# A change to a kernel

A Trainium2 kernel in raw Bass. Each change is traced through the code before it is run; then its result is given, and at the end why.

## The inputs

From the reference program:

~~~python
kernel_name = 'mk_vit_tower_d1_tok_img512_r4_66f744'
~~~

The reference program's inputs, by name, type and shape:

~~~text
x: float32 [64, 3, 112, 112]
L0_tok_W_patch: float32 [768, 128]
L0_tok_b_patch: float32 [128]
L0_tok_pos_embed: float32 [1, 49, 128]
L0_tok_W_coord: float32 [128, 8]
L0_tok_b_coord: float32 [8]
L0_tok_W_spinor: float32 [128, 4]
L0_tok_b_spinor: float32 [4]
L0_tok_W_embed: float32 [8, 128]
L0_tok_b_embed: float32 [128]
L0_tok_ln_gamma: float32 [128]
L0_tok_ln_beta: float32 [128]
L0_tok_W_out: float32 [128, 128]
L0_tok_b_out: float32 [128]
L0_attn_W: float32 [384, 128]
L0_attn_b: float32 [384]
L0_ffn_router_w: float32 [128, 4]
L0_ffn_router_b: float32 [4]
L0_ffn_enc_w1: float32 [4, 128, 256]
L0_ffn_enc_b1: float32 [4, 256]
L0_ffn_enc_w2: float32 [4, 256, 256]
L0_ffn_enc_b2: float32 [4, 256]
L0_ffn_enc_g: float32 [4, 256]
L0_ffn_enc_beta: float32 [4, 256]
L0_ffn_attn_in_w: float32 [4, 256, 768]
L0_ffn_attn_in_b: float32 [4, 768]
L0_ffn_attn_out_w: float32 [4, 256, 256]
L0_ffn_attn_out_b: float32 [4, 256]
L0_ffn_lstm_wi_f: float32 [4, 256, 1024]
L0_ffn_lstm_wh_f: float32 [4, 256, 1024]
L0_ffn_lstm_b_f: float32 [4, 1024]
L0_ffn_lstm_wi_b: float32 [4, 256, 1024]
L0_ffn_lstm_wh_b: float32 [4, 256, 1024]
L0_ffn_lstm_b_b: float32 [4, 1024]
L0_ffn_sig_w1: float32 [4, 512, 256]
L0_ffn_sig_b1: float32 [4, 256]
L0_ffn_sig_w2: float32 [4, 256, 256]
L0_ffn_sig_b2: float32 [4, 256]
L0_ffn_tan_w1: float32 [4, 512, 256]
L0_ffn_tan_b1: float32 [4, 256]
L0_ffn_tan_w2: float32 [4, 256, 256]
L0_ffn_tan_b2: float32 [4, 256]
L0_ffn_dec_w1: float32 [4, 256, 256]
L0_ffn_dec_b1: float32 [4, 256]
L0_ffn_dec_w2: float32 [4, 256, 128]
L0_ffn_dec_b2: float32 [4, 128]
L0_ffn_dec_g: float32 [4, 128]
L0_ffn_dec_beta: float32 [4, 128]
~~~

## The kernel

This version passes the check below. Parts that the changes do not touch are left out, as marked.

~~~python
from contextlib import ExitStack
import numpy as np
import concourse.bass as bass
from concourse import mybir
ALU = mybir.AluOpType
ACT = mybir.ActivationFunctionType
AX = mybir.AxisListType
F32 = mybir.dt.float32
BF16 = mybir.dt.bfloat16
P = 128
NB = 64
T = 49
N = NB * T
BC = 8
CH = BC * T
NCH = N // CH
# ... lines 17 to 22 stand in the diff
DF = 256
NH = 16
DH = DF // NH
TP = 64
# ... lines 27 to 31 left out
ENC_COLS = [("w1", 256), ("w2", 512), ("aiw", 1536), ("aow", 512), ("b1", 2), ("b2", 2), ("g", 2),
            ("beta", 2), ("bq", 2), ("bk", 2), ("bv", 2), ("bo", 2)]
DEC_COLS = [("sw1", 1024), ("tw1", 1024), ("sw2", 512), ("tw2", 512), ("dw1", 512), ("dw2", 256),
# ... lines 35 to 40 left out
    return sum(w for _, w in cols)
# ... lines 42 to 47 left out
class Steps:
    def __init__(self, sem, names):
        self.sem, self.names = sem, names.split()
        self.count = len(self.names)
    def before(self, it, shift=0):
        return it * self.count + (shift * self.count + 1)
    def after(self, it, name, shift=0):
        return it * self.count + (shift * self.count + self.names.index(name) + 2)
TOK_STEPS = ("embed addpos coord coordb sq2 proj man mul add mean center square var sqrt recip norm affine "
             "out store")
GRU_STEPS = ("mean center square var sqrt recip norm pre prebias preh hbias relu abs exp ln soft diff gates "
# ... lines 59 to 72 stand in the diff
        def sb(name, shape, dt=F32):
            return ctx.enter_context(nc.sbuf_tensor(name, shape, dt))
        def sem(name):
            return ctx.enter_context(nc.semaphore(name))
        memory = sb("memory", [P, 4 * N])
        hidden = sb("hidden", [P, 2 * N + 16])
        mixed = sb("mixed", [P, 2 * N])
# ... lines 80 to 83 left out
        lstm_sb = sb("lstm_sb", [P, LSTM_COLS])
        dec_sb = sb("dec_sb", [P, width(DEC_COLS)])
        const_sb = sb("const_sb", [P, width(CONST_COLS)])
        avg = sb("avg", [P, P])
        sel_sb = sb("sel_sb", [P, P])
# ... lines 89 to 97 stand in the diff
        enc = views(enc_sb, ENC_COLS)
        dec = views(dec_sb, DEC_COLS)
        tok = views(lstm_sb, TOK_COLS)
# ... lines 101 to 112 left out
        def bank(b, w=CH, rows=P):
            return ps[0:rows, b, 0:w]
        def two(b):
            return ps[:, b:b + 2, 0:CH]
        def tile(ap, m, w=CH):
            return ap[:, m * w:(m + 1) * w]
        def carve(base, start, *widths):
            got, at = [], start
            for w in widths:
                got.append(base[:, at:at + w])
                at += w
            return got, at
        def cols(i, s):
            return bass.ds(i * (STREAMS * CH) + s * CH, CH)
        patches_in, tokw_in, enc_in, lstm_in, lstmb_in, dec_in, saved = (
            sem(x) for x in ("patches_in", "tokw_in", "enc_in", "lstm_in", "lstmb_in", "dec_in", "saved"))
        clear, eps_set = sem("clear"), sem("eps_set")
        passed = sem("passed_pe"), sem("passed_pool")
        G = nc.gpsimd
# ... lines 132 to 134 left out
        en = [Steps(sem(f"enc_step{s}"), ENC_STEPS) for s in S4]
        ai = [Steps(sem(f"attin_step{s}"), IN_STEPS) for s in (0, 1)]
        ao = [Steps(sem(f"attout_step{s}"), OUT_STEPS) for s in (0, 1)]
        pr = [Steps(sem(f"pair_step{s}"), PAIR_STEPS) for s in (0, 1)]
        mk = [Steps(sem(f"mask_step{s}"), MASK_STEPS) for s in (0, 1)]
        su = [Steps(sem(f"sum_step{s}"), SUM_STEPS) for s in (0, 1)]
        de = [Steps(sem(f"dec_step{s}"), DEC_STEPS) for s in S4]
# ... lines 142 to 148 stand in the diff
        gates = sem("gates")
        v_cleared = sem("v_cleared")
        c_new, ig_new = sem("c_new"), sem("ig_new")
        c_tanh = sem("c_tanh")
        h_new = sem("h_new")
# ... lines 154 to 162 left out
        enc_space = [slots(memory, s * N, 2, 2, 1, 2) for s in S4]
        dec_space = [slots(base, start, 1, 1, 1, 2, 2)
                     for base, start in ((hidden, 0), (hidden, N), (mixed, 0), (mixed, N))]
        (km0, km1, prob0, prob1, pt0, pt1, rec0, rec1, hc0, hc1, vodd, mx0, mx1, ot0, ot1), att_end = carve(
            memory, 0, 1568, 1568, 1024, 1024, 784, 784, 196, 196, 2 * CH + 32, 2 * CH + 32, BC * 8 * 32, 16, 16, 2 * CH, 2 * CH)
        assert att_end <= 4 * N
        (qs0, qs1, ks0, ks1), _ = carve(dec_sb, 0, 2 * CH + 16, 2 * CH + 16, 2 * CH, 2 * CH)
# ... lines 170 to 172 left out
        rec = [rec0, rec1]
        mx = [mx0, mx1]
        vb = [v.rearrange("p (b h c) -> p b h c", b=BC, h=8) for v in (vbd[:, :], vodd)]
# ... lines 176 to 187 stand in the diff
            sp.dma_start(const_sb[:, :], consts).then_inc(tokw_in, 16)
            sp.dma_start(lstm_sb[:, 0:tw], tokw).then_inc(tokw_in, 16)
            sp.dma_start(wembed_sb, wembed).then_inc(tokw_in, 16)
            sp.dma_start(bcoord_sb, bcoord).then_inc(tokw_in, 16)
            sp.dma_start(bspin_sb, bspin).then_inc(tokw_in, 16)
            sp.dma_start(rb_sb, rbias.partition_broadcast(P)).then_inc(tokw_in, 16)
            sp.dma_start(mem4, patches[:, 0:4, :]).then_inc(patches_in, 16)
            sp.dma_start(mix2, patches[:, 4:6, :]).then_inc(patches_in, 16)
            with sp.Fori(0, E) as e:
                for c in (0, 1):
                    sp.wait_ge(ao[c].sem, ao[c].before(e * LOOPS))
                sp.dma_start(enc_sb[:, :], encw[e]).then_inc(enc_in, 16)
                for s in S4:
# ... lines 201 to 209 stand in the diff
                sp.wait_ge(de[s].sem, de[s].before(E * ITERS))
            sp.dma_start(out, acc[:, :]).then_inc(saved, 16)
            sp.wait_ge(saved, 16)
        @block.tensor
        def _(pe):
            def mm(o, l, r, start=True, stop=True, **kw):
                return pe.matmul(o, l, r, start=start, stop=stop, **kw)
            def average(st, it, need, s, m, x, k):
                pe.wait_ge(st[s].sem, st[s].after(it, need))
                for j in range(k):
                    last = mm(bank(2 * s + m), avg[:, :], tile(x, j), j == 0, j == k - 1)
                last.then_inc(st[s].sem, 1)
            def product(st, s, w, stride, rhs, k, ms=(0, 1)):
                for m in ms:
                    for j in range(k):
                        last = mm(bank(2 * s + m), w[:, j * stride + m * P:j * stride + (m + 1) * P], rhs(j),
                                  j == 0, j == k - 1)
# ... lines 227 to 233 stand in the diff
                    product(tk, s, tok["wp"], P, lambda j: mem4[:, j, cols(i, s)] if j < 4 else mix2[:, j - 4, cols(i, s)],
                            KP, (0,))
                for s in S4:
# ... lines 237 to 239 left out
                    mm(bank(2 * s, rows=4), tok["ws"], raw).then_inc(tk[s].sem, 1)
# ... lines 241 to 250 left out
                    pe.wait_ge(tk[s].sem, tk[s].after(i, "affine"))
# ... lines 252 to 261 left out
                    pe.wait_ge(gr[s].sem, gr[s].after(i, "norm"))
# ... lines 263 to 267 left out
            with pe.Fori(0, ITERS) as i:
# ... lines 269 to 273 left out
                for need, k in (("norm", 0), ("bias", 2)):
                    for s in S4:
                        pe.wait_ge(fi[s].sem, fi[s].after(i, need))
                        mm(bank(2 * s), wrep[:, k, :], xn[:, cols(i, s)])
                        mm(bank(2 * s + 1), wrep[:, k + 1, :], xn[:, cols(i, s)]).then_inc(fi[s].sem, 1)
            for s in S4:
                pe.wait_ge(fi[s].sem, fi[s].before(ITERS))
            with pe.Fori(0, E) as e:
                pe.wait_ge(enc_in, e * 16 + 16)
# ... lines 283 to 300 stand in the diff
                            at = k * 3 * DF + w0 + m * P
                            last = mm(bank(6 + m), enc["aiw"][:, at:at + P], hc[c][:, k, 0:CH], k == 0, k == 1)
                    last.then_inc(st.sem, 1)
                def project_q(c, it, shift):
                    pe.wait_ge(ai[c].sem, ai[c].after(it, "copy", shift))
                    project(c, 0, ai[c])
                def project_k(c, it, shift):
                    pe.wait_ge(ai[c].sem, ai[c].after(it, "qevac", shift))
                    project(c, DF, ai[c])
                def project_v(c, it, shift):
                    pe.wait_ge(ai[c].sem, ai[c].after(it, "kevac", shift))
                    for p in range(4):
                        for k in (0, 1):
                            for h in (0, 1):
                                b0 = (2 * p + h) * T
                                last = mm(ps[64 * h:64 * h + 64, 6 + p // 2, (p % 2) * DF:(p % 2 + 1) * DF],
# ... lines 317 to 324 stand in the diff
                                      tile(ot[c], k), k == 0, k == 1)
                    last.then_inc(ao[c].sem, 1)
                def scores(u, pit, shift):
                    c, p, st, b = u // 4 % 2, u % 4, pr[u % 2], 3 * (u % 2)
                    pe.wait_ge(mk[u % 2].sem, mk[u % 2].after(pit, "maskp", shift))
                    pe.wait_ge(st.sem, st.before(pit, shift))
                    for m in (0, 1):
                        for h in (0, 1):
                            b0 = m * CH + (2 * p + h) * T
                            last = mm(ps[64 * h:64 * h + 64, b + m, 0:CH], qs[c][:, b0:b0 + TP],
# ... lines 335 to 344 left out
                def weigh(u, pit, shift):
                    c, p, st, b = u // 4 % 2, u % 4, su[u % 2], 3 * (u % 2) + 2
                    pe.wait_ge(pr[u % 2].sem, pr[u % 2].after(pit, "turned", shift))
                    pe.wait_ge(st.sem, st.before(pit, shift))
                    for m in (0, 1):
                        for h in (0, 1):
                            for q in range(4):
                                at = m * 2 * T + h * T
                                mm(ps[32 * q:32 * q + 32, b, at:at + T], vb[c][:, 2 * p + h, 4 * m + q, :],
                                   probT[u % 2][:, 4 * m + q, h * T:(h + 1) * T])
                    for q in range(4):
                        last = mm(ps[32 * q:32 * q + 32, b, 4 * T:8 * T], const["onesbd"], probT[u % 2][:, q::4, :])
                    last.then_inc(st.sem, 1)
                def slot(i, u, first, final):
                    c, p = u // 4, u % 4
                    cit, pit = e * LOOPS + i, e * (2 * SLOTS) + i * (SLOTS // 2)
# ... lines 361 to 373 stand in the diff
                        project_k(*nxt)
# ... lines 375 to 385 stand in the diff
                project_q(0, e * LOOPS, 0)
                project_k(0, e * LOOPS, 0)
                project_v(0, e * LOOPS, 0)
                for u in range(SLOTS):
                    slot(0, u, True, False)
                with pe.Fori(1, LOOPS - 1) as i:
                    for u in range(SLOTS):
                        slot(i, u, False, False)
                for u in range(SLOTS):
# ... lines 395 to 409 stand in the diff
                                last = mm(ps[64 * d:64 * d + 64, 2 * par + half, :], xs4[:, par, k, 64 * d:64 * d + 64],
                                          wl[:, 2 * d, k, half * 512:half * 512 + 512], False, False,
                                          skip_group_check=True)
                            if half == 1 and k == 0 and between:
                                between()
                    last.then_inc(z_in, 1)
                def step(t, par, last_step=False):
                    pe.wait_ge(h_kept, e * (T + 1) + t + 1)
                    for half in (0, 1):
                        for k in (0, 1):
                            for d in (0, 1):
                                last = mm(ps[64 * d:64 * d + 64, 2 * par + half, :], hT2[:, k, 64 * d:64 * d + 64],
# ... lines 422 to 434 left out
                with pe.Fori(0, T // 2) as i:
                    step(i * 2, 0)
                    step(i * 2 + 1, 1)
                step(T - 1, 0, last_step=True)
# ... lines 439 to 448 stand in the diff
                        product(de, s, dec["tw1"], DF, lambda j: mem4[:, j, cols(i, s)], 4)
                    for need, w, src in (("trelu", "sw2", 3), ("sig", "tw2", 4), ("gate", "dw1", 3)):
                        for s in S4:
                            pe.wait_ge(de[s].sem, de[s].after(it, need))
                            product(de, s, dec[w], DF, lambda j: tile(dec_space[s][src], j), 2)
                    for s in S4:
# ... lines 455 to 463 stand in the diff
        @block.vector
        def _(dve):
            V = nc.vector
            def ts(o, i, a, b, op0, op1=None):
                return V.tensor_scalar(o, i, a, b, op0, op1) if op1 else V.tensor_scalar(o, i, a, None, op0)
            def center(st, it, s, x, src, need="mean", b=0):
                dve.wait_ge(st[s].sem, st[s].after(it, need))
                V.tensor_tensor(x, src, bank(2 * s + b), ALU.subtract).then_inc(st[s].sem, 1)
            def recip(st, it, s, rs):
                dve.wait_ge(st[s].sem, st[s].after(it, "sqrt"))
                V.reciprocal(rs, rs).then_inc(st[s].sem, 1)
            def norm(st, it, s, x, rs, k, o=None):
                dve.wait_ge(st[s].sem, st[s].after(it, "recip"))
# ... lines 477 to 490 stand in the diff
            dve.wait_ge(tokw_in, 96)
# ... lines 492 to 498 stand in the diff
                    dve.wait_ge(tk[s].sem, tk[s].after(i, "embed"))
                    V.tensor_tensor(raw.rearrange("p (b t) -> p b t", t=T),
                                    bank(2 * s).rearrange("p (b t) -> p b t", t=T),
                                    tok["pos"].unsqueeze(1).broadcast_to([P, BC, T]), ALU.add).then_inc(tk[s].sem, 1)
# ... lines 503 to 554 left out
            with dve.Fori(0, ITERS) as i:
# ... lines 556 to 587 left out
                for s in S4:
                    x, rs, lo, m1 = fin_space[s]
                    dve.wait_ge(fi[s].sem, fi[s].after(i, "recw"))
                    for k in range(E):
                        r = 32 * k
                        last = V.tensor_tensor(routed[r:r + 1, cols(i, s)], lo[r:r + 1, k * CH:(k + 1) * CH],
# ... lines 594 to 606 stand in the diff
                        norm(en, it, s, enc_space[s][0], enc_space[s][2], 2)
                for s in S4:
                    dve.wait_ge(en[s].sem, en[s].before(e * ITERS, ITERS))
                def q_evac(c, it, shift):
                    dve.wait_ge(ai[c].sem, ai[c].after(it, "q", shift))
                    for m in (0, 1):
                        last = ts(tile(qs[c], m), bank(6 + m), enc["bq"][:, m:m + 1], DH ** -0.5, ALU.add, ALU.mult)
# ... lines 614 to 628 stand in the diff
                        dve.wait_ge(pr[u % 2].sem, pr[u % 2].after(pit, "scores", shift - 1))
                    if p == 0:
                        dve.wait_ge(ai[c].sem, ai[c].after(cit, "kevac", cshift))
                    kk = ks[c][:, 2 * p * T:2 * (p + 1) * T].rearrange("p (b t) -> p b t", b=2)
                    V.tensor_tensor(masked[u % 2][:, 0, :, :, :], kk.unsqueeze(2).broadcast_to([P, 2, 8, T]),
                                    const["mask"].unsqueeze(1).unsqueeze(3).broadcast_to([P, 2, 8, T]),
                                    ALU.mult).then_inc(mk[u % 2].sem, 1)
                def finish_pair(u, pit, shift):
                    c, p, st, b = u // 4 % 2, u % 4, su[u % 2], 3 * (u % 2) + 2
                    dve.wait_ge(st.sem, st.after(pit, "pv", shift))
                    V.reciprocal(rec[u % 2], ps[:, b, 4 * T:8 * T]).then_inc(st.sem, 1)
                    dve.wait_ge(st.sem, st.after(pit, "recip", shift))
# ... lines 641 to 652 stand in the diff
                    has_next = not (final and c == 1)
                    sc = two(b).rearrange("p m (h t) -> p m h t", t=T)
                    mx3 = mx[u % 2].rearrange("p (m h) -> p m h", m=2)
                    if not (final and u == SLOTS - 1):
                        mask((u + 1) % SLOTS, cit, (u + 1) // SLOTS, pit, None if first and u == 0 else (u + 1) // 2)
                    dve.wait_ge(st.sem, st.after(pit, "scores", u // 2))
                    V.tensor_reduce(mx3, sc, AX.X, ALU.max).then_inc(st.sem, 1)
                    dve.wait_ge(st.sem, st.after(pit, "max", u // 2))
                    V.tensor_tensor(prob[u % 2][:, :, 0:T].rearrange("p (m h) t -> p m h t", m=2), sc,
# ... lines 662 to 673 stand in the diff
                q_evac(0, e * LOOPS, 0)
                mask(0, e * LOOPS, 0, None, None)
                dve.wait_ge(v_cleared, e + 1)
                v_evac(0, e * LOOPS, 0)
                for u in range(SLOTS):
                    slot(0, u, True, False)
                with dve.Fori(1, LOOPS - 1) as i:
                    for u in range(SLOTS):
                        slot(i, u, False, False)
# ... lines 683 to 707 stand in the diff
                    dve.wait_ge(gates, k * 3 + 1)
                    V.tensor_tensor(cell[:, :], cell[:, :], gate[:, DF:2 * DF], ALU.mult).then_inc(c_new, 1)
                    dve.wait_ge(gates, k * 3 + 2)
                    V.tensor_tensor(gate[:, 0:DF], gate[:, 0:DF], gate[:, 2 * DF:3 * DF], ALU.mult).then_inc(ig_new, 1)
                    dve.wait_ge(c_new, k * 2 + 1)
                    dve.wait_ge(ig_new, k + 1)
# ... lines 714 to 723 stand in the diff
                        x, sq, rs, a, b = dec_space[s]
# ... lines 725 to 735 stand in the diff
                        V.tensor_tensor(y, y, bank(2 * s + 1), ALU.mult).then_inc(de[s].sem, 1)
                    for s in S4:
                        y = dec_space[s][1]
                        dve.wait_ge(de[s].sem, de[s].after(it, "mulw"))
                        V.tensor_tensor(acc[:, cols(i, s)], acc[:, cols(i, s)], y, ALU.add).then_inc(de[s].sem, 1)
        @block.scalar
        def _(act):
            A = nc.scalar.activation
            ID = ACT.Identity
            def square(st, it, s, sq, x):
                act.wait_ge(st[s].sem, st[s].after(it, "center"))
                A(sq, x, ACT.Square).then_inc(st[s].sem, 1)
            def deviation(st, it, s, rs, m, scale=1.0):
                act.wait_ge(st[s].sem, st[s].after(it, "var"))
                A(rs, bank(2 * s + m), ACT.Sqrt, bias=eps[:, 0:1], scale=scale).then_inc(st[s].sem, 1)
            def evac(st, it, s, need, o, bias, func=ID):
                act.wait_ge(st[s].sem, st[s].after(it, need))
                for m in (0, 1):
                    last = A(tile(o, m), bank(2 * s + m), func, bias=bias[:, m:m + 1])
                last.then_inc(st[s].sem, 1)
# ... lines 756 to 770 left out
                    act.wait_ge(tk[s].sem, tk[s].after(i, "norm"))
# ... lines 772 to 774 left out
                    A(acc[:, cols(i, s)], bank(2 * s), ID, bias=tok["bo"]).then_inc(tk[s].sem, 1)
# ... lines 776 to 792 left out
                    act.wait_ge(gr[s].sem, gr[s].after(i, "relu"))
# ... lines 794 to 808 left out
            with act.Fori(0, ITERS) as i:
# ... lines 810 to 817 left out
                for s in S4:
                    lo = fin_space[s][2]
                    act.wait_ge(fi[s].sem, fi[s].after(i, "shift"))
                    A(lo, lo, ACT.Exp).then_inc(fi[s].sem, 1)
            with act.Fori(0, E) as e:
                with act.Fori(0, ITERS) as i:
                    it = e * ITERS + i
# ... lines 825 to 833 stand in the diff
                        act.wait_ge(en[s].sem, en[s].after(it, "norm"))
                        for m in (0, 1):
                            last = A(hid2[:, m, cols(i, s)], tile(enc_space[s][0], m), ID,
                                     bias=enc["beta"][:, m:m + 1], scale=enc["g"][:, m:m + 1])
                        last.then_inc(en[s].sem, 1)
                def k_evac(c, it, shift):
                    act.wait_ge(ai[c].sem, ai[c].after(it, "k", shift))
# ... lines 841 to 846 stand in the diff
                        last = A(mix2[:, m, bass.ds(chunk, CH)], bank(6 + m), ID, bias=enc["bo"][:, m:m + 1])
                    last.then_inc(ao[c].sem, 1)
                def slot(i, u, first, final):
                    c, p, st, b = u // 4, u % 4, pr[u % 2], 3 * (u % 2)
                    cit, pit = e * LOOPS + i, e * (2 * SLOTS) + i * (SLOTS // 2)
                    act.wait_ge(st.sem, st.after(pit, "shift", u // 2))
                    A(prob[u % 2][:, :, 0:T], prob[u % 2][:, :, 0:T], ACT.Exp).then_inc(st.sem, 1)
                    if p == 1 and not (first and c == 0):
# ... lines 855 to 865 stand in the diff
                    for u in range(SLOTS):
                        slot(i, u, False, False)
                for u in range(SLOTS):
                    slot(LOOPS - 1, u, False, True)
                store_out(1, e * LOOPS, LOOPS - 1, (NCH - 1) * CH)
                def lstm_step(t, par):
                    k = e * T + t
                    act.wait_ge(z_lo, k + 1)
                    A(gate[:, 0:2 * DF], ps[:, 2 * par, :], ACT.Sigmoid).then_inc(gates, 1)
                    act.wait_ge(z_hi, k + 1)
# ... lines 876 to 882 stand in the diff
                lstm_step(T - 1, 0)
                with act.Fori(0, ITERS) as i:
                    it = e * ITERS + i
                    for need, o, w, func in (("s1", 3, "sb1", ACT.Relu), ("t1", 4, "tb1", ACT.Relu),
                                             ("s2", 3, "sb2", ACT.Sigmoid), ("t2", 4, "tb2", ACT.Tanh),
                                             ("d1", 4, "db1", ACT.Relu)):
                        for s in S4:
# ... lines 890 to 900 stand in the diff
                          scale=dec["g"]).then_inc(de[s].sem, 1)
        @block.gpsimd
        def _(pool):
            G.memset(eps[:, :], EPS).then_inc(eps_set, 1)
            with pool.Fori(0, E) as e:
                def copy_chunk(c, it, shift, chunk):
                    pool.wait_ge(ai[c].sem, ai[c].before(it, shift))
                    held(pool)
                    for k in (0, 1):
                        last = G.tensor_copy(hc[c][:, k, :], hidden[:, bass.ds(chunk + k * N, CH + 16)])
# ... lines 911 to 952 left out
                with pool.Fori(0, T // 2 - 1) as i:
                    for par in (0, 1):
                        save(i * 2 + par)
                        pool.wait_ge(z_in, e * T + i * 2 + (par + 1))
                        held(pool)
                        turn(i * 2 + (par + 2), par)
                save(T - 3)
                pool.wait_ge(z_in, e * T + T - 2)
                held(pool)
# ... lines 962 to 968 stand in the diff
        if a.ndim == 2:
            a = a[:, :, None]
        e, r, w = a.shape
        parts.append(a.reshape(e, r // P, P, w).transpose(0, 2, 1, 3).reshape(e, P, -1))
    return np.ascontiguousarray(np.concatenate(parts, axis=2))
def kernel(**inputs):
# ... lines 975 to 988 left out
    consts = np.concatenate(
        [np.eye(P, dtype=f), np.kron(np.eye(8, dtype=f), np.ones((DH, 1), f)),
         np.kron(np.eye(2, dtype=f), np.ones((TP, DH), f))], axis=1)
    selw = np.zeros((E, P, P), f)
# ... lines 993 to 1003 stand in the diff
        "selw": selw, "encw": encw, "lstmw": lstmw, "lstmb": lstmb, "decw": decw,
    }
    arrays = {k: np.ascontiguousarray(v) for k, v in arrays.items()}
# ... lines 1007 to 1013 left out
~~~

## The check

Each version is built for the chip and then run in the instruction-level simulator with its race detector on. The run must end, and the outputs must be finite and agree with the reference within bounds. A version can fail by a data race, a semaphore race, a deadlock, NaN or inf, wrong values, a read of memory that it has not written, or a refusal by the build. The simulator fills memory that was never written with NaN and refuses most reads of bytes that still belong to an earlier tile.

## Change 1, to the kernel above

~~~diff
--- before.py
+++ after.py
@@ -17,6 +17,7 @@
 STREAMS = 4
 S4 = range(STREAMS)
 ITERS = NCH // STREAMS
+SPLIT_CHUNK = 4
 SLOTS = 8
 LOOPS = NCH // 2
 E = 4
@@ -59,14 +60,14 @@
              "gh ready")
 FIN_STEPS = ("mean center square var sqrt recip norm route bias route2 bias2 max1 max2 shift exp sum1 sum2 "
              "recw weight")
-ENC_STEPS = "w1 relu w2 bias mean center square var sqrt recip norm affine"
-IN_STEPS = "copy q qevac k kevac v vevac"
-OUT_STEPS = "addbv out store"
+ENC_STEPS = "w1 relu w2 square bias var sqrt recip norm affine"
+IN_STEPS = "copy q qevac k kevac v veven vodd"
+OUT_STEPS = "out store"
 MASK_STEPS = "maskv maskp"
 PAIR_STEPS = "scores max shift exp turn turned"
 SUM_STEPS = "pv recip norm"
-DEC_STEPS = ("s1 srelu t1 trelu s2 sig t2 tanh gate d1 drelu d2 bias mean center square var sqrt recip norm "
-             "affine route mulw add")
+DEC_STEPS = ("s1 srelu t1 trelu s2 sig t2 tanh gate d1 drelu d2 square var sqrt recip norm affine route "
+             "mulw add")
 def build(nc, patches, tokw, wembed, bcoord, bspin, rbias, consts, selw, encw, lstmw, lstmb, decw, out):
     ctx = ExitStack()
     with ctx:
@@ -89,9 +90,10 @@
         vbd = sb("vbd", [P, BC * 8 * 32])
         cell = sb("cell", [P, DF])
         hstep = sb("hstep", [P, DF])
-        tcell = sb("tcell", [P, DF])
         eps = sb("eps", [P, 1])
-        ones3 = sb("ones3", [P, TP], BF16)
+        ones_fb = sb("ones_fb", [P, 2, TP], BF16)
+        bias3 = sb("bias3", [P, 4 * DF], BF16)
+        rowsum = sb("rowsum", [P, 4])
         ps = ctx.enter_context(nc.psum_tensor("ps", [P, 8, 512], F32))
         const = views(const_sb, CONST_COLS)
         ident = const["ident"]
@@ -142,7 +144,12 @@
         scan = sem("scan")
         SCAN = 4
         bias_split = sem("bias_split")
-        SPLIT = 7
+        SPLIT = 6
+        bias_products = sem("bias_products")
+        enc_prep = sem("enc_prep")
+        dec_mean = sem("dec_mean")
+        dec_prep = sem("dec_prep")
+        PREP = 4
         x_turned = sem("x_turned")
         z_in = sem("z_in")
         z_lo, z_hi = sem("z_lo"), sem("z_hi")
@@ -176,12 +183,20 @@
         hc = [v.rearrange("p (k n) -> p k n", k=2) for v in (hc0, hc1)]
         qs, ks = (qs0, qs1), (ks0, ks1)
         ot = (ot0, ot1)
-        (b32, btmp, b3f, gate, xs, hT), _ = carve(hidden, 0, 2048, 1024, 1024, 1024, 512, 256)
+        (b32, btmp), _ = carve(mixed, SPLIT_CHUNK * CH, 4 * DF, 2 * DF)
         btmp = btmp.bitcast(BF16)
-        bias3 = b3f.bitcast(BF16)
+        (gate, xs, hT), _ = carve(hidden, 0, 4 * DF, 4 * P, DF)
         xs4 = xs.rearrange("p (r k c) -> p r k c", r=2, k=2)
         hT2 = hT.rearrange("p (k c) -> p k c", k=2)
         wl = lstm_sb[:, :].rearrange("p (w k n) -> p w k n", w=4, k=2)
+        def v_places(c, o, copy):
+            for half in (0, 1):
+                for h in (0, 1):
+                    src = ps[64 * h:64 * h + 64, 6 + half, :].rearrange(
+                        "p (b g o d) -> p b g o d", b=2, g=8, o=2)[:, :, :, o, :]
+                    last = copy(vb[c][64 * o:64 * o + 64, 4 * half + h:4 * half + h + 3:2, :,
+                                      DH * o:DH * (o + 1)], src)
+            return last
         block = ctx.enter_context(nc.Block())
         @block.sync
         def _(sp):
@@ -201,9 +216,11 @@
                     sp.wait_ge(fi[s].sem, fi[s].before(ITERS))
                 sp.wait_ge(h_saved, e * (2 * T) + 1)
                 sp.dma_start(lstm_sb[:, :], lstmw[e]).then_inc(lstm_in, 16)
+                for s in S4:
+                    sp.wait_ge(de[s].sem, de[s].before(e * ITERS))
+                sp.dma_start(b32, lstmb[e]).then_inc(lstmb_in, 16)
                 for c in (0, 1):
                     sp.wait_ge(ao[c].sem, ao[c].before((e + 1) * LOOPS))
-                sp.dma_start(b32, lstmb[e].partition_broadcast(P)).then_inc(lstmb_in, 16)
                 sp.dma_start(dec_sb[:, :], decw[e]).then_inc(dec_in, 16)
                 sp.dma_start(sel_sb[:, :], selw[e]).then_inc(dec_in, 16)
             for s in S4:
@@ -227,7 +244,7 @@
                 last.then_inc(st[s].sem, 1)
             pe.wait_ge(tokw_in, 96)
             pe.wait_ge(patches_in, 32)
-            pe.wait_ge(clear, 2)
+            pe.wait_ge(clear, 5)
             with pe.Fori(0, ITERS) as i:
                 for s in S4:
                     pe.wait_ge(tk[s].sem, tk[s].before(i))
@@ -283,18 +300,25 @@
                 for s in S4:
                     pe.wait_ge(de[s].sem, de[s].before(e * ITERS))
                 held(pe)
+                for k in (0, 1):
+                    mm(ps[:, 7, 0:1], avg[:, :], enc["b2"][:, k:k + 1], k == 0, k == 1)
+                for m in (0, 1):
+                    for k in (0, 1):
+                        last = mm(ps[:, 7, 2 + m:3 + m], enc["aow"][:, k * DF + m * P:k * DF + (m + 1) * P],
+                                  enc["bv"][:, k:k + 1], k == 0, k == 1)
+                last.then_inc(bias_products, 1)
                 with pe.Fori(0, ITERS) as i:
                     it = e * ITERS + i
                     for s in S4:
                         pe.wait_ge(en[s].sem, en[s].before(it))
+                        if s == 3:
+                            pe.wait_ge(enc_prep, e * PREP + PREP)
                         product(en, s, enc["w1"], 0, lambda j: xn[:, cols(i, s)], 1)
                     for s in S4:
                         pe.wait_ge(en[s].sem, en[s].after(it, "relu"))
                         product(en, s, enc["w2"], DF, lambda j: tile(enc_space[s][3], j), 2)
                     for s in S4:
-                        average(en, it, "bias", s, 0, enc_space[s][0], 2)
-                    for s in S4:
-                        average(en, it, "square", s, 1, enc_space[s][1], 2)
+                        average(en, it, "bias", s, 1, enc_space[s][1], 2)
                 def project(c, w0, st):
                     for m in (0, 1):
                         for k in (0, 1):
@@ -317,8 +341,9 @@
                                           hc[c][:, k, b0:b0 + TP],
                                           enc["aiw"][:, k * 3 * DF + 2 * DF:(k + 1) * 3 * DF], k == 0, k == 1)
                     last.then_inc(ai[c].sem, 1)
-                def project_out(c, it, shift):
-                    pe.wait_ge(ao[c].sem, ao[c].after(it, "addbv", shift))
+                def project_out(c, pit, pshift):
+                    for q in (0, 1):
+                        pe.wait_ge(su[q].sem, su[q].after(pit, "norm", pshift))
                     for m in (0, 1):
                         for k in (0, 1):
                             last = mm(bank(6 + m), enc["aow"][:, k * DF + m * P:k * DF + (m + 1) * P],
@@ -361,13 +386,15 @@
                     scores(u, pit, u // 2)
                     nxt = (1 - c, cit, c)
                     has_next = not (final and c == 1)
+                    if p == 0 and not (first and u == 0):
+                        weigh((u - 1) % SLOTS, pit, (u - 1) // 2)
                     if p == 0 and has_next:
-                        pe.wait_ge(ai[c].sem, ai[c].after(cit, "vevac"))
+                        pe.wait_ge(ai[c].sem, ai[c].after(cit, "vodd"))
                         project_q(*nxt)
                     if p == 1 and not (first and c == 0):
                         if has_next:
                             pe.wait_ge(ai[1 - c].sem, ai[1 - c].after(cit, "qevac", c))
-                        project_out(1 - c, cit, c - 1)
+                        project_out(1 - c, pit, u // 2 - 1)
                     if p == 2 and has_next:
                         if not (first and c == 0):
                             pe.wait_ge(ao[1 - c].sem, ao[1 - c].after(cit, "store", c - 1))
@@ -375,11 +402,11 @@
                     if p == 3 and has_next:
                         project_v(*nxt)
                     if u == 1:
-                        pe.wait_ge(ai[0].sem, ai[0].after(cit, "vevac"))
+                        pe.wait_ge(ai[0].sem, ai[0].after(cit, "vodd"))
                     if u == 5:
-                        pe.wait_ge(ai[1].sem, ai[1].after(cit, "vevac"))
-                    if not (first and u == 0):
-                        weigh((u - 1) % SLOTS, pit, (u - 1) // 2)
+                        pe.wait_ge(ai[1].sem, ai[1].after(cit, "vodd"))
+                    if p != 0:
+                        weigh(u - 1, pit, (u - 1) // 2)
                     turn_probs(u, pit, u // 2)
                 for s in S4:
                     pe.wait_ge(en[s].sem, en[s].before(e * ITERS, ITERS))
@@ -395,15 +422,15 @@
                     slot(LOOPS - 1, u, False, True)
                 weigh(SLOTS - 1, e * (2 * SLOTS), 2 * SLOTS - 1)
                 pe.wait_ge(ao[0].sem, ao[0].after(e * LOOPS, "store", LOOPS - 1))
-                project_out(1, e * LOOPS, LOOPS - 1)
+                project_out(1, e * (2 * SLOTS), 2 * SLOTS - 1)
                 pe.wait_ge(lstm_in, e * 16 + 16)
                 pe.wait_ge(bias_split, e * SPLIT + SPLIT)
                 def input_part(t, par, between=None):
                     pe.wait_ge(x_turned, e * T + t + 1)
                     for half in (0, 1):
                         for d in (0, 1):
-                            mm(ps[64 * d:64 * d + 64, 2 * par + half, :], ones3[:, :],
-                               bias3[:, d * 1024 + half * 512:d * 1024 + half * 512 + 512],
+                            mm(ps[64 * d:64 * d + 64, 2 * par + half, :], ones_fb[:, d, :],
+                               bias3[:, half * 512:half * 512 + 512],
                                True, False, skip_group_check=True)
                         for k in (0, 1):
                             for d in (0, 1):
@@ -439,10 +466,13 @@
                 pe.wait_ge(dec_in, e * 32 + 32)
                 pe.wait_ge(h_saved, e * (2 * T) + 2 * T + 1)
                 held(pe)
+                mm(ps[:, 7, 0:1], avg[:, :], dec["db2"]).then_inc(dec_mean, 1)
                 with pe.Fori(0, ITERS) as i:
                     it = e * ITERS + i
                     for s in S4:
                         pe.wait_ge(de[s].sem, de[s].before(it))
+                        if s == 3:
+                            pe.wait_ge(dec_prep, e * PREP + PREP)
                         product(de, s, dec["sw1"], DF, lambda j: mem4[:, j, cols(i, s)], 4)
                     for s in S4:
                         pe.wait_ge(de[s].sem, de[s].after(it, "srelu"))
@@ -455,9 +485,7 @@
                         pe.wait_ge(de[s].sem, de[s].after(it, "drelu"))
                         product(de, s, dec["dw2"], P, lambda j: tile(dec_space[s][4], j), 2, (0,))
                     for s in S4:
-                        average(de, it, "bias", s, 1, dec_space[s][0], 1)
-                    for s in S4:
-                        average(de, it, "square", s, 0, dec_space[s][1], 1)
+                        average(de, it, "square", s, 1, dec_space[s][1], 1)
                     for s in S4:
                         pe.wait_ge(de[s].sem, de[s].after(it, "affine"))
                         mm(bank(2 * s + 1), sel_sb[:, :], routed[:, cols(i, s)]).then_inc(de[s].sem, 1)
@@ -477,14 +505,27 @@
                 x3 = x.rearrange("p (k n) -> p k n", k=k)
                 V.tensor_tensor(x3 if o is None else o, x3, rs.unsqueeze(1).broadcast_to([P, k, CH]),
                                 ALU.mult).then_inc(st[s].sem, 1)
+            def centre(prep, e, w, wide):
+                w3 = w.rearrange("p (k n) -> p k n", k=2)
+                n = e * PREP
+                V.tensor_reduce(rowsum[:, 0:2], w3, AX.X, ALU.add).then_inc(prep, 1)
+                dve.wait_ge(prep, n + 1)
+                ts(rowsum[:, 2:4], rowsum[:, 0:2], 1.0 / wide, None, ALU.mult).then_inc(prep, 1)
+                dve.wait_ge(prep, n + 2)
+                V.tensor_tensor(w3, w3, rowsum[:, 2:4].unsqueeze(2).broadcast_to([P, 2, wide]),
+                                ALU.subtract).then_inc(prep, 1)
             V.memset(avg[:, :], 1.0 / P)
             V.memset(hidden[:, 2 * N:2 * N + 16], 0.0)
             V.memset(vbd[:, :], 0.0)
             V.memset(routed[:, :], 0.0)
-            V.memset(ones3[:, :], 0.0).then_inc(clear, 1)
+            V.memset(ones_fb[:, :, :], 0.0).then_inc(clear, 1)
             dve.wait_ge(clear, 1)
             for r in (0, 32, 64):
-                V.memset(ones3[r:r + 1, :], 1.0)
+                V.memset(ones_fb[r:r + 2, 1, :], 1.0)
+                V.memset(ones_fb[r:r + 1, 0, :], 1.0).then_inc(clear, 1)
+            dve.wait_ge(clear, 4)
+            for r in (0, 32, 64):
+                V.memset(ones_fb[r:r + 1, 1, :], 0.0)
             started = [st.sem for st in tk + gr + fi + en + ai + ao + pr + mk + su + de] + [h_saved]
             for c, first in enumerate(started):
                 V.memset(cell[:, c:c + 1], 0.0).then_inc(first, 1)
@@ -492,7 +533,7 @@
             V.memset(ones4, 1.0)
             V.tensor_copy(wrep, tok["wr"].unsqueeze(2).broadcast_to([P, E, P]))
             ts(tok["pos"], tok["pos"], tok["bp"], None, ALU.add).then_inc(clear, 1)
-            dve.wait_ge(clear, 2)
+            dve.wait_ge(clear, 5)
             with dve.Fori(0, ITERS) as i:
                 for s in S4:
                     raw = tok_space[s][3]
@@ -594,13 +635,20 @@
                                                x[r:r + 1, :], ALU.mult)
                     last.then_inc(fi[s].sem, 1)
             with dve.Fori(0, E) as e:
+                dve.wait_ge(enc_in, e * 16 + 16)
+                centre(enc_prep, e, enc["w2"], DF)
+                dve.wait_ge(bias_products, e + 1)
+                V.scalar_tensor_tensor(out=enc["b2"], in0=ps[:, 7, 0:1].broadcast_to([P, 2]), scalar=-0.5,
+                                       in1=enc["b2"], op0=ALU.mult, op1=ALU.add)
+                V.tensor_tensor(enc["bo"], enc["bo"], ps[:, 7, 2:4], ALU.add).then_inc(enc_prep, 1)
                 with dve.Fori(0, ITERS) as i:
                     it = e * ITERS + i
                     for s in S4:
-                        x3 = enc_space[s][0].rearrange("p (k n) -> p k n", k=2)
-                        dve.wait_ge(en[s].sem, en[s].after(it, "mean"))
-                        V.scalar_tensor_tensor(out=x3, in0=bank(2 * s).unsqueeze(1).broadcast_to([P, 2, CH]),
-                                               scalar=-0.5, in1=x3, op0=ALU.mult, op1=ALU.add).then_inc(en[s].sem, 1)
+                        dve.wait_ge(en[s].sem, en[s].after(it, "w2"))
+                        for m in (0, 1):
+                            last = ts(tile(enc_space[s][0], m), bank(2 * s + m), enc["b2"][:, m:m + 1], None,
+                                      ALU.add)
+                        last.then_inc(en[s].sem, 1)
                     for s in S4:
                         recip(en, it, s, enc_space[s][2])
                     for s in S4:
@@ -614,15 +662,7 @@
                     last.then_inc(ai[c].sem, 1)
                 def v_evac(c, it, shift):
                     dve.wait_ge(ai[c].sem, ai[c].after(it, "v", shift))
-                    for half in (0, 1):
-                        for h in (0, 1):
-                            for o in (0, 1):
-                                src = ps[64 * h:64 * h + 64, 6 + half, :].rearrange(
-                                    "p (b g o d) -> p b g o d", b=2, g=8, o=2)[:, :, :, o, :]
-                                last = V.tensor_copy(
-                                    vb[c][64 * o:64 * o + 64, 4 * half + h:4 * half + h + 3:2, :, DH * o:DH * (o + 1)],
-                                    src)
-                    last.then_inc(ai[c].sem, 1)
+                    v_places(c, 0, V.tensor_copy).then_inc(ai[c].sem, 1)
                 def mask(u, cit, cshift, pit, shift):
                     c, p = u // 4 % 2, u % 4
                     if shift is not None:
@@ -641,12 +681,22 @@
                     o = ot[c].rearrange("p (m n) -> p m n", m=2)[:, :, 2 * p * T:2 * (p + 1) * T]
                     V.tensor_tensor(o, ps[:, b, 0:4 * T].rearrange("p (m n) -> p m n", m=2),
                                     rec[u % 2].rearrange("p (m n) -> p m n", m=2), ALU.mult).then_inc(st.sem, 1)
-                def add_bv(c, pit, shift):
-                    for q in (0, 1):
-                        dve.wait_ge(su[q].sem, su[q].after(pit, "norm", shift))
-                    for m in (0, 1):
-                        last = ts(tile(ot[c], m), tile(ot[c], m), enc["bv"][:, m:m + 1], None, ALU.add)
-                    last.then_inc(ao[c].sem, 1)
+                def split_bias(step):
+                    if step == 0:
+                        dve.wait_ge(lstmb_in, e * 16 + 16)
+                    else:
+                        dve.wait_ge(bias_split, e * SPLIT + step)
+                    if step % 2 == 0:
+                        V.tensor_copy(btmp, b32).then_inc(bias_split, 1)
+                    else:
+                        r = 16 * (step - 1)
+                        V.tensor_copy(bias3[r:r + 32, :], btmp[r:r + 32, :])
+                        if step == 1:
+                            V.tensor_copy(bias3[96:128, :], btmp[96:128, :])
+                        if step < SPLIT - 1:
+                            V.tensor_tensor(b32, b32, btmp, ALU.subtract).then_inc(bias_split, 1)
+                        else:
+                            V.memset(cell[:, :], 0.0).then_inc(bias_split, 1)
                 def slot(i, u, first, final):
                     c, p, st, b = u // 4, u % 4, pr[u % 2], 3 * (u % 2)
                     cit, pit = e * LOOPS + i, e * (2 * SLOTS) + i * (SLOTS // 2)
@@ -662,12 +712,12 @@
                                     mx3.unsqueeze(3).broadcast_to([P, 2, 8, T]), ALU.subtract).then_inc(st.sem, 1)
                     if p == 0 and has_next:
                         q_evac(1 - c, cit, c)
+                    if p == 3 and has_next:
+                        v_evac(1 - c, cit, c)
                     if not (first and u == 0):
                         finish_pair((u - 1) % SLOTS, pit, (u - 1) // 2)
-                    if p == 0 and not (first and c == 0):
-                        add_bv(1 - c, pit, (u - 1) // 2)
-                    if p == 3 and has_next:
-                        v_evac(1 - c, cit, c)
+                    if first and 1 <= u <= SPLIT:
+                        split_bias(u - 1)
                 for c in (0, 1):
                     V.memset(prob[c][:, :, T:TP], 0.0)
                     V.memset(qs[c][:, 2 * CH:2 * CH + 16], 0.0)
@@ -683,25 +733,8 @@
                 for u in range(SLOTS):
                     slot(LOOPS - 1, u, False, True)
                 finish_pair(SLOTS - 1, e * (2 * SLOTS), 2 * SLOTS - 1)
-                add_bv(1, e * (2 * SLOTS), 2 * SLOTS - 1)
-                dve.wait_ge(lstmb_in, e * 16 + 16)
-                n = e * SPLIT
-                V.tensor_copy(btmp, b32).then_inc(bias_split, 1)
-                dve.wait_ge(bias_split, n + 1)
-                V.tensor_copy(bias3[0:32, :], btmp[0:32, :])
-                V.tensor_copy(bias3[96:128, :], btmp[96:128, :])
-                V.tensor_tensor(b32, b32, btmp, ALU.subtract).then_inc(bias_split, 1)
-                dve.wait_ge(bias_split, n + 2)
-                V.tensor_copy(btmp, b32).then_inc(bias_split, 1)
-                dve.wait_ge(bias_split, n + 3)
-                V.tensor_copy(bias3[32:64, :], btmp[32:64, :])
-                V.tensor_tensor(b32, b32, btmp, ALU.subtract).then_inc(bias_split, 1)
-                dve.wait_ge(bias_split, n + 4)
-                V.tensor_copy(btmp, b32).then_inc(bias_split, 1)
-                dve.wait_ge(bias_split, n + 5)
-                V.tensor_copy(bias3[64:96, :], btmp[64:96, :]).then_inc(bias_split, 1)
-                V.memset(cell[:, :], 0.0).then_inc(bias_split, 1)
-                dve.wait_ge(bias_split, n + SPLIT)
+                for c in (0, 1):
+                    dve.wait_ge(ai[c].sem, ai[c].before((e + 1) * LOOPS))
                 V.memset(hT, 0.0).then_inc(h_kept, 1)
                 with dve.Fori(0, T) as t:
                     k = e * T + t
@@ -714,10 +747,14 @@
                     V.tensor_tensor(cell[:, :], cell[:, :], gate[:, 0:DF], ALU.add).then_inc(c_new, 1)
                     dve.wait_ge(c_tanh, k + 1)
                     dve.wait_ge(gates, k * 3 + 3)
-                    V.tensor_tensor(hstep[:, :], gate[:, 3 * DF:], tcell[:, :], ALU.mult).then_inc(h_new, 1)
+                    V.tensor_tensor(hstep[:, :], gate[:, 3 * DF:], hstep[:, :], ALU.mult).then_inc(h_new, 1)
                     dve.wait_ge(h_turned, k + 1)
                     dve.wait_ge(h_saved, k * 2 + 1)
                     V.tensor_copy(hT, ps[:, 4, 0:DF]).then_inc(h_kept, 1)
+                dve.wait_ge(dec_in, e * 32 + 32)
+                centre(dec_prep, e, dec["dw2"], P)
+                dve.wait_ge(dec_mean, e + 1)
+                V.tensor_tensor(dec["db2"], dec["db2"], ps[:, 7, 0:1], ALU.subtract).then_inc(dec_prep, 1)
                 with dve.Fori(0, ITERS) as i:
                     it = e * ITERS + i
                     for s in S4:
@@ -725,11 +762,11 @@
                         dve.wait_ge(de[s].sem, de[s].after(it, "tanh"))
                         V.tensor_tensor(a, a, b, ALU.mult).then_inc(de[s].sem, 1)
                     for s in S4:
-                        center(de, it, s, dec_space[s][0], dec_space[s][0], b=1)
-                    for s in S4:
                         recip(de, it, s, dec_space[s][2])
                     for s in S4:
-                        norm(de, it, s, dec_space[s][0], dec_space[s][2], 1)
+                        dve.wait_ge(de[s].sem, de[s].after(it, "recip"))
+                        V.scalar_tensor_tensor(out=dec_space[s][0], in0=bank(2 * s), scalar=dec["db2"],
+                                               in1=dec_space[s][2], op0=ALU.add, op1=ALU.mult).then_inc(de[s].sem, 1)
                     for s in S4:
                         y = dec_space[s][1]
                         dve.wait_ge(de[s].sem, de[s].after(it, "route"))
@@ -825,9 +862,7 @@
                     for s in S4:
                         evac(en, it, s, "w1", enc_space[s][3], enc["b1"], ACT.Relu)
                     for s in S4:
-                        evac(en, it, s, "w2", enc_space[s][0], enc["b2"])
-                    for s in S4:
-                        square(en, it, s, enc_space[s][1], enc_space[s][0])
+                        evac(en, it, s, "w2", enc_space[s][1], enc["b2"], ACT.Square)
                     for s in S4:
                         deviation(en, it, s, enc_space[s][2], 1, scale=0.5)
                     for s in S4:
@@ -841,6 +876,9 @@
                     for m in (0, 1):
                         last = A(tile(ks[c], m), bank(6 + m), ID, bias=enc["bk"][:, m:m + 1])
                     last.then_inc(ai[c].sem, 1)
+                def v_evac(c, it, shift):
+                    act.wait_ge(ai[c].sem, ai[c].after(it, "v", shift))
+                    v_places(c, 1, lambda o, i: A(o, i, ACT.Copy)).then_inc(ai[c].sem, 1)
                 def store_out(c, it, shift, chunk):
                     act.wait_ge(ao[c].sem, ao[c].after(it, "out", shift))
                     for m in (0, 1):
@@ -855,11 +893,15 @@
                         store_out(1 - c, cit, c - 1, i * (2 * CH) + (c - 1) * CH)
                     if p == 2 and not (final and c == 1):
                         k_evac(1 - c, cit, c)
+                    if p == 3 and not (final and c == 1):
+                        v_evac(1 - c, cit, c)
                     act.wait_ge(st.sem, st.after(pit, "turn", u // 2))
                     src = ps[:, b:b + 2, :].rearrange("p m (hb t) -> p m hb t", t=TP)[:, :, :, 0:T]
                     A(probT[u % 2].rearrange("p (m h) (b t) -> p m (h b) t", m=2, b=2), src,
                       ACT.Copy).then_inc(st.sem, 1)
                 k_evac(0, e * LOOPS, 0)
+                act.wait_ge(v_cleared, e + 1)
+                v_evac(0, e * LOOPS, 0)
                 for u in range(SLOTS):
                     slot(0, u, True, False)
                 with act.Fori(1, LOOPS - 1) as i:
@@ -876,7 +918,7 @@
                     A(gate[:, 2 * DF:3 * DF], ps[:, 2 * par + 1, 0:DF], ACT.Tanh).then_inc(gates, 1)
                     A(gate[:, 3 * DF:], ps[:, 2 * par + 1, DF:], ACT.Sigmoid).then_inc(gates, 1)
                     act.wait_ge(c_new, k * 2 + 2)
-                    A(tcell[:, :], cell[:, :], ACT.Tanh).then_inc(c_tanh, 1)
+                    A(hstep[:, :], cell[:, :], ACT.Tanh).then_inc(c_tanh, 1)
                 with act.Fori(0, T // 2) as i:
                     lstm_step(i * 2, 0)
                     lstm_step(i * 2 + 1, 1)
@@ -890,11 +932,9 @@
                             evac(de, it, s, need, dec_space[s][o], dec[w], func)
                     for s in S4:
                         act.wait_ge(de[s].sem, de[s].after(it, "d2"))
-                        A(dec_space[s][0], bank(2 * s), ID, bias=dec["db2"]).then_inc(de[s].sem, 1)
-                    for s in S4:
-                        square(de, it, s, dec_space[s][1], dec_space[s][0])
-                    for s in S4:
-                        deviation(de, it, s, dec_space[s][2], 0)
+                        A(dec_space[s][1], bank(2 * s), ACT.Square, bias=dec["db2"]).then_inc(de[s].sem, 1)
+                    for s in S4:
+                        deviation(de, it, s, dec_space[s][2], 1)
                     for s in S4:
                         act.wait_ge(de[s].sem, de[s].after(it, "norm"))
                         A(dec_space[s][1], dec_space[s][0], ID, bias=dec["beta"],
@@ -962,7 +1002,7 @@
                 turn(T - 1, 0)
                 save(T - 2)
                 save(T - 1)
-def pack(inputs, names, rows):
+def pack(inputs, names):
     parts = []
     for name in names:
         a = np.asarray(inputs["L0_ffn_" + name])
@@ -993,11 +1033,12 @@
     for k in range(E):
         selw[k, 32 * k] = 1.0
     encw = pack(inputs, ["enc_w1", "enc_w2", "attn_in_w", "attn_out_w", "enc_b1", "enc_b2", "enc_g", "enc_beta",
-                         "attn_in_b", "attn_out_b"], 0)
+                         "attn_in_b", "attn_out_b"])
     decw = pack(inputs, ["sig_w1", "tan_w1", "sig_w2", "tan_w2", "dec_w1", "dec_w2", "sig_b1", "sig_b2", "tan_b1",
-                         "tan_b2", "dec_b1", "dec_b2", "dec_g", "dec_beta"], 0)
-    lstmw = pack(inputs, ["lstm_wi_f", "lstm_wh_f", "lstm_wi_b", "lstm_wh_b"], 0)
-    lstmb = np.concatenate([np.asarray(inputs["L0_ffn_lstm_b_f"]), np.asarray(inputs["L0_ffn_lstm_b_b"])], axis=1)
+                         "tan_b2", "dec_b1", "dec_b2", "dec_g", "dec_beta"])
+    lstmw = pack(inputs, ["lstm_wi_f", "lstm_wh_f", "lstm_wi_b", "lstm_wh_b"])
+    lstmb = np.stack([np.asarray(inputs["L0_ffn_lstm_b_f"]), np.asarray(inputs["L0_ffn_lstm_b_b"])], axis=1)
+    lstmb = np.tile(lstmb, (1, P // 2, 1))
     arrays = {
         "patches": patches, "tokw": tokw, "wembed": t["W_embed"], "bcoord": t["b_coord"][:, None],
         "bspin": t["b_spinor"][:, None], "rbias": np.asarray(inputs["L0_ffn_router_b"]), "consts": consts,
~~~

### Trace

1. Hunks in order.
- `SPLIT_CHUNK = 4`; step lists for `en`, `ai`, `ao` and `de` change.
- `tcell` and `ones3` go; `ones_fb`, `bias3` [P,1024] bf16 and `rowsum` arrive; new semaphores, `SPLIT = 6`, `PREP = 4`.
- `b32` and `btmp` are carved from `mixed`; `v_places` reads PSUM banks 6 and 7 and writes `vb`.
- SP: the `b32` DMA moves earlier. PE: `clear` 5, bias products in bank 7, `enc_prep` and `dec_prep` waits, `weigh` reordered, `project_out` waits on `su`.
- DVE: `centre`, the `ones_fb` memsets, encoder `bias`, `v_evac` with o=0, `split_bias`, `hstep` reuse, decoder norm.
- ACT: Square evacuation, `v_evac` with o=1, Tanh into `hstep`. Host: `lstmb` tiled to 128 rows.

2. `clear`. The increments are the zero memset (1), three `ones_fb[r:r + 1, 0, :]` memsets (2 to 4) and the `tok["pos"]` op (5). The waits for 4 and 5 agree. The last memsets zero `ones_fb[r:r + 1, 1, :]` behind `wait_ge(clear, 4)`, which leaves d=0 on rows 0, 32, 64 and d=1 on rows 1, 33, 65. The tiled `lstmb` has forward on even rows and backward on odd rows, so the layouts match. Start partitions are 0, 32 and 64.

3. Encoder steps, it=0. `names.index` gives w1=0, relu=1, w2=2, square=3, bias=4, and `after` adds 2. The semaphore starts at 1, then w1 makes 2, relu 3, w2 4. Two engines now wait on that same value:
- ACT: `evac(en, it, s, "w2", enc_space[s][1], enc["b2"], ACT.Square)` waits `after(it, "w2")` = 4 and reads `bank(2 * s + m)` for m = 0, 1 on 128 partitions.
- DVE: `dve.wait_ge(en[s].sem, en[s].after(it, "w2"))`, also 4, then `ts(tile(enc_space[s][0], m), bank(2 * s + m), ...)` reads the same banks and partitions.

Is either read ordered behind the other? The step list puts `bias` after `square` (value 5), but the DVE line names "w2". No other wait stands between them on either engine. For s=0 both are released by the one PE increment and both begin on bank 0. The Trainium skill, PSUM — Partial Sum Buffer, states that two engines on one bank and quadrant at once raise a collision error, ScalarE read against VectorE read included, and that colliding readers mostly get wrong data. This is an unordered PSUM bank conflict on the first encoder trip of e=0.

4. Counts behind step 3. ACT and DVE each add 1, giving 5 and 6 in either order. PE `average(en, it, "bias", ...)` waits for 6, which needs both increments, and writes bank 2s+1 only then. No line waits on 5. The remaining steps var 7, sqrt 8, recip 9, norm 10 and affine 11 equal `before(1)` = 11. The counting is unambiguous, so the fault is the bank, with no semaphore race here.

5. V evacuation. With q=3, qevac=4, k=5, kevac=6 and v=7, `after(it, "v")` = 7 is awaited by both `v_evac` functions. In `v_places` the source is `ps[64 * h:64 * h + 64, 6 + half, :]`, where `o` selects only columns. DVE (o=0) and ACT (o=1) walk half and h in the same order, so both read bank 6, partitions 0 to 63, first. The page cited in step 3 says disjoint columns of one bank and quadrant still collide. In the prologue DVE has `mask` ahead of it and ACT has `k_evac`; neither orders one `v_evac` after the other. PE waits `after(cit, "vodd")` = 9, which needs both. This is a second conflict of the same kind, met later. The writes go to partitions 0 to 63 and 64 to 127 of `vb`, which are disjoint.

6. Encoder preparation, e=0. `centre` raises `enc_prep` to 1, 2, 3 with waits between, and the `bo` add makes 4. Does anything hold the w2 matmul until `w2` is centred? PE waits `e * PREP + PREP` at s=3 of the w1 loop, before any w2 product, which closes it. The same wait keeps bank 7 from the s=3 product until DVE has read it. PE's read of `enc["b2"]` precedes DVE's write through `bias_products`. ACT reads `b2` after w2, hence after `enc_prep` = 4. DVE's own pointer read of `b2` follows its wait for w2. The two bank-7 groups run one after another: column 0 is complete before the next `start`, which clears bits and leaves data.

7. Arithmetic. `avg` is 1/128 over two k tiles, so column 0 holds twice the mean of `b2`, and `scalar=-0.5` removes the mean. Row-centring `w2` over DF outputs centres the product. Folding `aow`ᵀ·`bv` into `bo` holds because the softmax rows sum to 1. In the decoder `dw2` is 256 wide with k=2 and wide=128, and `db2` loses its 128-mean. The values agree.

8. `b32` in `mixed`. It starts at 4·392 = 1568 and runs to 2592, with `btmp` up to 3104, inside m=0 of `mix2` (0 to 3136), chunks 4 to 7. SP waits on `de.before(e * ITERS)` and `fi`, so earlier users are finished. `split_bias` runs at u=1 to 6 of i=0. Chunk 4 is stored at i=2, u=5, after `su` norms that DVE issues later than the split. Step 5 increments on the `cell` memset, behind the `bias3[64:96]` copy of `btmp`; the order of that read against the later ACT write rests on DVE program order plus later DVE increments. Six increments match `SPLIT`. r takes 0, 32, 64, and rows 96 to 127 are written at step 1, so all of `bias3` is filled.

9. `project_out` waits. With `pit` counting 4 per i: u=1 gives shift −1 (pairs 6 and 7 of the previous trip), u=5 gives shift 1 (pairs 2 and 3), and the tail gives 15. Pair 7's `weigh` is issued at u=0 and pair 3's at u=4, each before the wait, and DVE finishes them in those same slots. `ao` now counts out and store, 2 steps. In slot p=0, `weigh` precedes `project_q`, which DVE's `q_evac` needs; `weigh` waits on the previous `turned` and on norm of u−3, both issued in earlier slots. No cycle forms.

10. `hstep`. ACT's Tanh write at step k must follow the readers of step k−1. It waits `c_new`, which follows the gates, which follow `z_lo` from PE's `step`, which waits `h_kept`; that copy waits `h_turned` and `h_saved` at `k * 2 + 1`. The `save` body is left out, so which read that count covers is not printed.

11. Decoder. ACT Square reads bank 2s, PE writes 2s+1 after "square", and DVE reads bank 2s after "recip": one chain. `dec_prep` guards bank 7 at s=3 and precedes the `dw2` product. The scalar `dec["db2"]` and `in1` are SBUF and `in0` is the single PSUM input, which is legal.

12. Weighing. Counts, shapes and arithmetic close. SBUF grows by about 1.2 KiB net per partition, so a refusal for space is a minor risk. Two places leave ACT and DVE reading one PSUM bank with no order on any schedule: the encoder w2 banks (step 3, first) and banks 6 and 7 (step 5). The forecast is a PSUM bank conflict reported as a data race at the first encoder trip.

Verdict before the run: it fails with a data race (chance of passing: 17 in 100).

### Result

The version failed with a data race.

~~~text
PsumBankConflict: PSUM bank conflict (core 0): Activation READ(ps) and the earlier DVE READ(ps) both use PSUM bank 0, partitions 0-31, and nothing orders them: the earlier instruction is DVE instruction #274 and engine Activation is only synchronized with DVE instructions through #273.
Prior Instruction I-2934 : DVE TensorScalarPtr wait:S[enc_step0]>=R[DVE_tmp_2931] out=[dt.float32@memory_set:[[12544, 128], [1, 392]]] in=[dt.float32@ps_set:[[4096, 128], [1, 392]], dt.float32@enc_sb_set+2818:[[2832, 128], [1, 1]]] op0=AluOpType.add reverse0=False op1=AluOpType.bypass reverse1=False apply_transpose=False is_tensor_scalar_addr=False is_scalar_tensor_tensor=False is_tensor_tensor_scan=False negate_second_output=False 
Current Instruction I-3956 : ACT Activation wait:S[enc_step0]>=R[Activation_tmp_3953] out=[dt.float32@memory_set+784:[[12544, 128], [1, 392]]] in=[dt.float32@ps_set:[[4096, 128], [1, 392]], dt.float32@enc_sb_set+2818:[[2832, 128], [1, 1]], 1, 0] func=ActivationFunctionType.Square 
  F
~~~

## Trying a fix

Step 3 found this: on `enc_step0`, DVE's `TensorScalarPtr` (I-2934, instruction #274) and ACT's Square (I-3956) read bank 0, partitions 0-31; ACT is synchronized only through #273. DVE must wait for "square". Step 5's banks 6 and 7 need the same order: ACT behind "veven".

~~~diff
--- before.py
+++ after.py
@@ -645,5 +645,5 @@
                     it = e * ITERS + i
                     for s in S4:
-                        dve.wait_ge(en[s].sem, en[s].after(it, "w2"))
+                        dve.wait_ge(en[s].sem, en[s].after(it, "square"))
                         for m in (0, 1):
                             last = ts(tile(enc_space[s][0], m), bank(2 * s + m), enc["b2"][:, m:m + 1], None,
@@ -878,5 +878,5 @@
                     last.then_inc(ai[c].sem, 1)
                 def v_evac(c, it, shift):
-                    act.wait_ge(ai[c].sem, ai[c].after(it, "v", shift))
+                    act.wait_ge(ai[c].sem, ai[c].after(it, "veven", shift))
                     v_places(c, 1, lambda o, i: A(o, i, ACT.Copy)).then_inc(ai[c].sem, 1)
                 def store_out(c, it, shift, chunk):
~~~

For it=0 DVE now waits for 5, which only ACT's Square supplies after w2 made 4; ACT's V copies wait for 8, which only DVE's copies supply after 7. The increments, and so every total, stay the same. DVE's V copy waits on nothing that follows ACT's, so no cycle arises. A hidden fault in the LSTM, decoder or left-out lines remains the main risk. Chance of passing: 77 in 100.

The patched version passed the check.

The run passes, though not on a chip. It confirms that DVE's encoder bias behind "square" clears the reported conflict; the V wait was never tested alone. Both waits cure by real order. ACT and DVE still share both jobs, but give up reading one stream's w2 banks, or one chunk's V result, at the same time. No further place to mend shows in the printed code.

## Why change 1 failed

The rule comes from the Trainium skill, PSUM — Partial Sum Buffer: two engines on one bank and quadrant at once collide, even when both only read. On a chip, overlapping reads raise `PSUM_COLLISION` and mostly return wrong data; this kernel was not run there.

Before the change only ACT read these banks after "w2", and DVE read `bank(2 * s)` only after "mean".

The trace in hindsight. Step 3 decided it, naming both lines, the shared value 4 and bank 0; that the trip is it=0 is likely, since the message prints only registers.

Step 6 is false in "The two bank-7 groups": there are three, in columns 0, 2 and 3, each opened at `k == 0`. Its conclusion holds.

No run reported step 5's conflict. The patched version puts ACT's V copies behind DVE's.

Step 10 rested on the left-out `save` body, and step 8 on DVE program order. The patch changes neither, and the pass settles both doubts for the simulator only. The space doubt of step 12 is a matter for the build, which also let the failing version through to its run.

To carry over. When a change adds a second engine reading a matmul result, compare the waits of both readers. Waits for the same semaphore value do not order the readers, and unless another chain of waits does, their reads of the same PSUM bank and quadrant can collide, even in disjoint columns. Check that one reader waits, directly or through other waits, on an increment attached to the other's read, or to a later compute instruction or drain of that engine, or that the two use different banks or different quadrants.
